# A change to a kernel

A Trainium2 kernel in raw Bass. Each change is traced through the code before it is run; then its result is given, and at the end why.

## The inputs

From the reference program:

~~~python
kernel_name = 'mk_prb_d1_jaxref_r8_989fe9'
_drawn_inputs = setup_inputs
def setup_inputs(seed: int=0):
    np.random.seed(seed)
    _w = jnp.asarray
    def _L0_attn_setup():
        import jax, jax.numpy as jnp
        import numpy as np
        H = 16
        TOPK_RATIO = 0.05
        LN_EPS = 1e-05
        def _layernorm(t, gamma, beta):
            mu = t.mean(-1, keepdims=True)
            var = t.var(-1, keepdims=True)
            return (t - mu) * jax.lax.rsqrt(var + LN_EPS) * gamma + beta
        key = jax.random.key(seed)
        ks = jax.random.split(key, 4)
        B, N, C = (2, 256, 128)
        x = jax.random.normal(ks[0], (B, N, C), dtype=jnp.float32)
        Wqkv = jax.random.normal(ks[1], (3 * C, C), dtype=jnp.float32) * (1.0 / np.sqrt(C))
        Wproj = jax.random.normal(ks[2], (C, C), dtype=jnp.float32) * (1.0 / np.sqrt(C))
        return {'x': x, 'Wqkv': Wqkv, 'bqkv': jnp.zeros((3 * C,), jnp.float32), 'q_gamma': jnp.ones((C // H,), jnp.float32), 'q_beta': jnp.zeros((C // H,), jnp.float32), 'k_gamma': jnp.ones((C // H,), jnp.float32), 'k_beta': jnp.zeros((C // H,), jnp.float32), 'alpha': jnp.full((H,), 0.5, jnp.float32), 'Wproj': Wproj, 'bproj': jnp.zeros((C,), jnp.float32)}
    _L0_attn_in = _L0_attn_setup()
    def _L0_ffn_setup():
        import jax, jax.numpy as jnp
        import numpy as np
        NUM_OPS, B, T, D = (8, 8, 64, 128)
        key = jax.random.key(seed)
        k1, k2, k3, k4 = jax.random.split(key, 4)
        x = jax.random.normal(k1, (B, T, D), dtype=jnp.float32)
        W = jax.random.normal(k2, (NUM_OPS, D, D), dtype=jnp.float32) * 0.02
        b = jnp.zeros((NUM_OPS, D), dtype=jnp.float32)
        logits = 0.001 * jax.random.normal(k3, (NUM_OPS,), dtype=jnp.float32)
        u = jax.random.uniform(k4, (NUM_OPS,), dtype=jnp.float32, minval=1e-06, maxval=1.0 - 1e-06)
        return {'x': x, 'W': W, 'b': b, 'logits': logits, 'u': u}
    _L0_ffn_in = _L0_ffn_setup()
    _d = {'L0_attn_x': _L0_attn_in['x'], 'L0_attn_Wqkv': _L0_attn_in['Wqkv'], 'L0_attn_bqkv': _L0_attn_in['bqkv'], 'L0_attn_q_gamma': _L0_attn_in['q_gamma'], 'L0_attn_q_beta': _L0_attn_in['q_beta'], 'L0_attn_k_gamma': _L0_attn_in['k_gamma'], 'L0_attn_k_beta': _L0_attn_in['k_beta'], 'L0_attn_alpha': _L0_attn_in['alpha'], 'L0_attn_Wproj': _L0_attn_in['Wproj'], 'L0_attn_bproj': _L0_attn_in['bproj'], 'L0_ffn_W': _L0_ffn_in['W'], 'L0_ffn_b': _L0_ffn_in['b'], 'L0_ffn_logits': _L0_ffn_in['logits'], 'L0_ffn_u': _L0_ffn_in['u']}
    _x0 = _d['L0_attn_x']
    _d['L0_attn_x'] = jax.random.normal(jax.random.fold_in(jax.random.key(seed), 1), (32, 256, 128), dtype=_x0.dtype)
    del _x0
    return _d
def setup_inputs(seed=0):
    import zlib
    import numpy as np
    out = dict(_drawn_inputs(seed))
    spreads = {'L0_attn_bqkv': (0.0, 0.1),
     'L0_attn_q_gamma': (1.0, 0.2),
     'L0_attn_q_beta': (0.0, 0.1),
     'L0_attn_k_gamma': (1.0, 0.2),
     'L0_attn_k_beta': (0.0, 0.8),
     'L0_attn_alpha': (0.5, 0.6),
     'L0_attn_bproj': (0.0, 0.1),
     'L0_ffn_b': (0.0, 0.1)}
    factors = {}
    for name, (base, spread) in spreads.items():
        noise = np.random.default_rng([zlib.crc32(name.encode()), seed]).standard_normal(out[name].shape)
        drawn = base * np.exp(spread * noise) if base else spread * noise
        out[name] = jnp.asarray(drawn.astype(out[name].dtype))
    for name, factor in factors.items():
        out[name] = (out[name] * factor).astype(out[name].dtype)
    return out
~~~

## The kernel

This version passes the check below. Parts that the changes do not touch are left out, as marked.

~~~python
from contextlib import ExitStack
import numpy as np
import concourse.bass as bass
from concourse import mybir
F32 = mybir.dt.float32
BF16 = mybir.dt.bfloat16
ALU = mybir.AluOpType
ACT = mybir.ActivationFunctionType
AX_X = mybir.AxisListType.X
P = 128
H = 16
D = 8
C = H * D
N = 256
NT = N // P
TOPK = max(1, int(N * 0.05))
LN_EPS = 1e-5
# ... lines 18 to 20 left out
UNITS = H // 2
TILES = 4
QUADS = H // 4
VW = 32
VA = D + 1
REMOVED = -1.0
HUGE = float(2 ** 40)
PARTS = 3
SLOTS = [(0, 0), (0, 1), (0, 2), (1, 0), (1, 1), (1, 2), (2, 0), (2, 1)]
ROWS = len(SLOTS) * D
POOL_TILES = 3
def wait(engine, semaphore, value):
    if isinstance(value, int) and value <= 0:
        return None
    return engine.wait_ge(semaphore, value)
def wait_alone(engine, semaphore, value, passed):
    w = wait(engine, semaphore, value)
    if w is not None:
        w.then_inc(passed, 1)
def build(nc, x, Wqkv, bqkv, q_gamma, q_beta, k_gamma, k_beta, alpha, Wproj, bproj, W, bW, logits, u, y):
    B = x.shape[0]
    OPS = W.shape[0]
    assert x.shape[1:] == (N, C) and 2 * ROWS == P
    scratch = nc.dram_tensor("part_slots", (2, H * ROWS, N), BF16, kind="Internal").ap()
    x_t = x.rearrange("b (t p) c -> b p t c", p=P)
    y_t = y.rearrange("b (t p) c -> b p t c", p=P)
    def exists(batch):
        return not isinstance(batch, int) or 0 <= batch < B
    with ExitStack() as ctx:
# ... lines 50 to 55 left out
        ident = sb("ident", [P, P])
        minus_huge = sb("minus_huge", [P, P], BF16)
        own_head = sb("own_head", [P, H, VA])
        ones_row = sb("ones_row", [1, P])
        w_in = sb("w_in", [P, 4, P])
        w_qk = sb("w_qk", [P, 2 * C])
        w_v = sb("w_v", [P, C])
        w_proj = sb("w_proj", [P, C])
        w_mean = sb("w_mean", [P, 2 * H])
        b_row = sb("b_row", [1, 3 * C])
# ... lines 66 to 83 left out
        xnT = sb("xnT", [P, 2, N])
        qk_sq = sb("qk_sq", [P, NT * 2 * C])
        qk_raw = sb("qk_raw", [P, NT * 2 * C])
        qk_ss = sb("qk_ss", [P, NT * 2 * H])
        qk_ln = sb("qk_ln", [P, NT * 2 * H])
        qk_rstd = sb("qk_rstd", [P, NT * 2 * H])
        qk_a = sb("qk_a", [P, NT * 2 * C])
        qk_b = sb("qk_b", [P, NT * 2 * C])
        qkn = sb("qkn", [P, NT * 2 * C])
        qkT = sb("qkT", [P, 2, N])
        residue = sb("residue", [P, 2, 2, N])
        part = sb("part", [P, PARTS, 2, N], BF16)
# ... lines 96 to 103 left out
        v_aug = sb("v_aug", [P, 2, NT, H, VW])
        kv = sb("kv", [P, H, VA])
        qfT = sb("qfT", [P, N])
# ... lines 107 to 109 left out
        base = sb("base", [P, 2, NT, C])
        top8 = sb("top8", [P, 2, TILES, 8])
        drop8 = sb("drop8", [P, 2, TILES, 8])
        e8 = sb("e8", [P, 2, TILES, 8])
        next8 = sb("next8", [P, 4, TILES, 8])
        rest = sb("rest", [P, TILES, N])
        negmax = sb("negmax", [P, 2, TILES])
        e = sb("e", [P, 4, TILES, N])
        below = sb("below", [P, 4, TILES, N], BF16)
        kept = sb("kept", [P, 4, 2, NT, N])
        z = sb("z", [P, 2, NT, H])
        oT = sb("oT", [P, 2, QUADS, N])
        den = sb("den", [P, 3, NT, H])
        o_sparse = sb("o_sparse", [P, NT, C])
        o_sum = sb("o_sum", [P, NT, C])
        osT = sb("osT", [P, N])
        proj = sb("proj", [P, NT, C])
        out_sb = sb("out_sb", [P, NT, C])
        score_ps = ps("score_ps", [P, 2, 2, NT, N])
        turn_ps = ps("turn_ps", [P, 2, NT, N])
        pv_ps = ps("pv_ps", [P, 512])
        work_ps = ps("work_ps", [P, 512])
        names = """const_loaded w_loaded x_loaded y_stored pool_const pool_step setup_v setup_a setup_p gate_step
# ... lines 133 to 136 left out
            n_step qkn_ready w_qkT qkT_copied part_ready residue_ready slots_written slots_loaded
            dmax_ready dsub_ready dexp_ready dsum_ready drec_ready feat_ready
            w_v_ready v_copied w_kv kv_ready w_qfT qfT_copied w_lin linz_step lin_ready
            w_ffn ffn_copied base_ready
            w_turn den_step osp_ready osum_ready w_osT osT_copied w_proj_ready proj_copied
            y_ready""".split()
# ... lines 143 to 155 stand in the diff
        def _(sp):
            for i, src in enumerate((Wqkv[0:P], Wqkv[P:2 * P], Wqkv[2 * P:3 * P], Wproj)):
                sp.dma_start(w_in[:, i, :], src).then_inc(s["w_loaded"], 16)
            for b in range(2):
                sp.dma_start(x_sb[:, b], x_t[b]).then_inc(s["x_loaded"], 16)
            sp.dma_start(b_row[:, :], bqkv.rearrange("(o c) -> o c", o=1)).then_inc(s["const_loaded"], 16)
            sp.dma_start(b_out[:, :], bproj.rearrange("(o c) -> o c", o=1)).then_inc(s["const_loaded"], 16)
            for i, (g_in, b_in) in enumerate(((q_gamma, q_beta), (k_gamma, k_beta))):
                sp.dma_start(gamma_in[:, i, :], g_in.partition_broadcast(P)).then_inc(s["const_loaded"], 16)
                sp.dma_start(beta_in[:, i, :], b_in.partition_broadcast(P)).then_inc(s["const_loaded"], 16)
            sp.dma_start(mix[:, 0, :], alpha.partition_broadcast(P)).then_inc(s["const_loaded"], 16)
            sp.dma_start(gate[:, 0, :], logits.partition_broadcast(P)).then_inc(s["const_loaded"], 16)
            sp.dma_start(gate[:, 1, :], u.partition_broadcast(P)).then_inc(s["const_loaded"], 16)
            sp.dma_start(w_ops[:, :, :], W.rearrange("o d e -> d o e")).then_inc(s["const_loaded"], 16)
# ... lines 170 to 175 stand in the diff
                if exists(it + 1):
                    wait_alone(sp, s["slots_loaded"], 32 * (it + 1), s["waits_passed"])
                    for p in range(PARTS):
                        wait_alone(sp, s["part_ready"], PARTS * (it + 1) + p + 1, s["waits_passed"])
                        for slot, parts in enumerate(SLOTS):
                            for side in range(2):
                                if parts[side] == p:
                                    dst = scratch[side].rearrange("(h s d) n -> s h d n", h=H, d=D)[slot]
                                    sp.dma_start(dst, part[:, p, side, :]).then_inc(s["slots_written"], 16)
                    wait_alone(sp, s["slots_written"], 16 * 2 * len(SLOTS) * (it + 2), s["waits_passed"])
                    wait_alone(sp, s["scores_ready"], UNITS * it, s["waits_passed"])
# ... lines 187 to 195 stand in the diff
        def _(pool):
            def select(out, op, fill, base_, pattern, mult, n):
                pool.wait_ge(s["pool_step"], n)
                return nc.gpsimd.affine_select(out=out, in_=out, compare_op=op, fill=fill, base=base_,
                                               pattern=pattern, channel_multiplier=mult)
# ... lines 201 to 203 left out
            nc.gpsimd.memset(ones_row[:], 1.0).then_inc(s["pool_const"], 1)
            nc.gpsimd.memset(v_aug[:], 0.0).then_inc(s["pool_step"], 1)
            select(ident[:], ALU.not_equal, 1.0, 0, [[-1, P]], 1, 4).then_inc(s["pool_const"], 1)
            select(minus_huge[:], ALU.not_equal, -HUGE, 0, [[-1, P]], 1, 4).then_inc(s["pool_const"], 1)
            select(own_head[:], ALU.is_ge, 0.0, 0, [[-D, H], [0, VA]], 1, 4).then_inc(s["pool_step"], 1)
# ... lines 209 to 214 stand in the diff
                return ap.rearrange("p (t f) -> p t f", t=NT)
            def heads(ap):
# ... lines 217 to 226 stand in the diff
                            wait_alone(pool, s["next_ready"], TILES * (g - 2) + t + 1, s["waits_passed"])
# ... lines 228 to 283 stand in the diff
            step = [0]
            def setup(ins):
                step[0] += 1
                ins.then_inc(s["setup_p"], 1)
# ... lines 288 to 304 left out
            def stage_gate():
# ... lines 306 to 308 left out
                for i in range(OPS):
                    last = nc.vector.memset(gate[:, 4, i:i + 1], float(OPS - i))
# ... lines 311 to 325 left out
                nc.vector.tensor_tensor(b_out[:], b_out[:], b_sel[:], ALU.add).then_inc(s["setup_v"], 1)
# ... lines 327 to 330 left out
                wait_alone(dve, semaphore, value, s["waits_passed"])
            def body(it, par):
                nxt = 1 - par
# ... lines 334 to 342 left out
                def following(u_, t):
                    alone(s["rest_ready"], TILES * (it * UNITS + u_ - 1) + t + 1)
                    nc.vector.max(next8[:, (u_ - 1) % 4, t, :], rest[:, t, :]).then_inc(s["next_ready"], 1)
                def extra(u_, k):
                    if u_ == 0 and k == 0 and exists(it + 1):
# ... lines 348 to 360 stand in the diff
                            nc.vector.tensor_scalar(lin_z[:, 0], w[:, :, :, D], Z_EPS, None,
                                                    ALU.add).then_inc(s["linz_step"], 1)
                        if k == 2:
                            dve.wait_ge(s["linz_step"], 3 * it + 1)
# ... lines 365 to 370 left out
                        if k == 4:
                            dve.wait_ge(s["linz_step"], 3 * it + 3)
                            nc.vector.tensor_tensor(
                                lin[:, par].rearrange("p t (h d) -> p (t h) d", d=D),
                                work_ps[:, 0:NT * H * VA].rearrange("p (g e) -> p g e", e=VA)[:, :, 0:D],
                                lin_z[:, 2].rearrange("p t h -> p (t h)").unsqueeze(2).to_broadcast([P, NT * H, D]),
                                ALU.mult).then_inc(s["lin_ready"], 1)
                    if u_ == 3 and k == 0 and exists(it + 1):
# ... lines 379 to 387 stand in the diff
                            nc.vector.scalar_tensor_tensor(out=den[:, 0, t], in0=z[:, nxt, t], scalar=SUM_EPS,
                                                           in1=w[:, :, D], op0=ALU.mult,
                                                           op1=ALU.add).then_inc(s["den_step"], 1)
# ... lines 391 to 393 left out
                        if k == 3:
                            dve.wait_ge(s["den_step"], n + 2)
                            nc.vector.tensor_tensor(den[:, 2, t], den[:, 1, t], mix[:, 2, :],
                                                    ALU.mult).then_inc(s["den_step"], 1)
                        if k == 4:
                            dve.wait_ge(s["den_step"], n + 3)
# ... lines 400 to 411 stand in the diff
                    if u_ == 5 and exists(it + 1):
                        if k == 5:
# ... lines 414 to 423 stand in the diff
                            nc.vector.tensor_scalar(xn[:, t], x_sb[:, par, t], x_mv[:, t, 0:1], x_rstd[:, t:t + 1],
                                                    ALU.subtract, ALU.mult).then_inc(s["xn_ready"], 1)
                if isinstance(it, int) and it == -1:
# ... lines 427 to 463 left out
        def _(act):
# ... lines 465 to 469 left out
            def stage_gate():
                act.wait_ge(s["setup_v"], 6)
                nc.scalar.activation(gate[:, 9, :], gate[:, 3, :], ACT.Exp,
                                     accum_out=gate[:, 5, 0:1]).then_inc(s["gate_step"], 1)
# ... lines 474 to 478 left out
            def body(it, par):
                nxt = 1 - par
                if isinstance(it, int) and it == -1:
                    stage_gate()
                for u_ in range(UNITS):
                    g = it * UNITS + u_
                    if exists(it if u_ >= 2 else it - 1):
                        r = (u_ - 2) % 4
                        act.wait_ge(s["next_ready"], TILES * (g - 1))
# ... lines 488 to 493 stand in the diff
                        nc.scalar.copy(ffn[:], work_ps[:, 0:NT * C].rearrange("p (t c) -> p t c", t=NT)).then_inc(
                            s["ffn_copied"], 1)
                    if u_ == 0 and exists(it + 1):
                        act.wait_ge(s["ss_ready"], it + 2)
                        nc.scalar.activation(qk_ln[:], qk_ss[:], ACT.Ln, scale=1.0 / D,
                                             bias=LN_EPS).then_inc(s["qk_logged"], 1)
# ... lines 500 to 526 stand in the diff
                        for side, factor in enumerate((1.0 / SCORE_SCALE, 1.0)):
                            nc.scalar.activation(dst[:, :, side, :], sub[:, :, side, :], ACT.Exp,
                                                 scale=factor).then_inc(s["dexp_ready"], 1)
                    if u_ == 5 and exists(it + 2):
                        act.wait_ge(s["x_mean"], NT * (it + 3))
                        nc.scalar.activation(x_ln[:], x_mv[:, :, 1], ACT.Ln, bias=LN_EPS).then_inc(
                            s["x_logged"], 1)
                        act.wait_ge(s["x_logged"], it + 3)
                        nc.scalar.activation(x_rstd[:], x_ln[:], ACT.Exp, scale=-0.5).then_inc(
                            s["x_rstd_ready"], 1)
# ... lines 537 to 581 stand in the diff
            mm = nc.tensor.matmul
            pe.wait_ge(s["w_loaded"], 16 * 4)
            pe.wait_ge(s["pool_const"], 6)
            for i in range(4):
                last = nc.tensor.transpose(work_ps[:, i * P:(i + 1) * P], w_in[:, i, :], ident[:])
            last.then_inc(s["w_xT"], 1)
            def body(it, par):
                nxt = 1 - par
                def scores(u_):
                    g1 = it * UNITS + u_ + 1
                    side, v_ = (par, u_ + 1) if u_ < UNITS - 1 else (nxt, 0)
# ... lines 593 to 595 left out
                    for t in range(TILES):
                        hh, nt = t // 2, t % 2
                        rows = slice(ROWS * hh, ROWS * (hh + 1))
                        last = mm(score_ps[:, v_ % 2, hh, nt, :], q_slots[rows, side, v_, nt * P:(nt + 1) * P],
                                  k_slots[rows, side, v_, :], start=True, stop=True)
                    last.then_inc(s["scores_ready"], 1)
                def turn(u_):
                    g2 = it * UNITS + u_ - 3
                    r = (u_ - 3) % 4
                    pe.wait_ge(s["below_pool"], POOL_TILES * (g2 + 1))
                    pe.wait_ge(s["below_act"], (TILES - POOL_TILES) * (g2 + 1))
                    for hh in range(2):
                        wait(pe, s["turn_copied"], 2 * (g2 - 1) + hh + 1)
                        for nt in range(NT):
                            t = 2 * hh + nt
                            for mc in range(NT):
                                dst = turn_ps[:, hh, mc, nt * P:(nt + 1) * P]
                                keys = slice(mc * P, (mc + 1) * P)
                                mm(dst, e[:, r, t, keys], ident[:], start=True, stop=False, is_transpose=True)
                                last = mm(dst, below[:, r, t, keys], minus_huge[:], start=False, stop=True)
                        last.then_inc(s["turn_ready"], 1)
                def product(u_):
                    quad = it * QUADS + (u_ - 5) // 2
                    side = par if u_ >= 5 else nxt
# ... lines 620 to 625 stand in the diff
                            last = mm(pv_ps[32 * j:32 * (j + 1), 0:N], v_aug[:, side, mc, 4 * q + j, :],
# ... lines 627 to 637 stand in the diff
                            mm(dst, xnT[:, par, t * P:(t + 1) * P], w_sel[:], start=True, stop=False)
                            last = mm(dst, ones_row[:], b_out[:], start=False, stop=True)
# ... lines 640 to 730 stand in the diff
          "L0_ffn_logits", "L0_ffn_u"]
def kernel(**inputs):
    import concourse.bacc as bacc
# ... lines 734 to 745 left out
~~~

## The check

Each version is built for the chip and then run in the instruction-level simulator with its race detector on. The run must end, and the outputs must be finite and agree with the reference within bounds. A version can fail by a data race, a semaphore race, a deadlock, NaN or inf, wrong values, a read of memory that it has not written, or a refusal by the build. The simulator fills memory that was never written with NaN and refuses most reads of bytes that still belong to an earlier tile.

## Change 1, to the kernel above

~~~diff
--- before.py
+++ after.py
@@ -143,13 +143,13 @@
         s = {n: sem(n) for n in names}
         block = ctx.enter_context(nc.Block())
         def iterations(engine, body):
-            for it in (-2, -1, 0):
+            first, last = 2, B - 2
+            for it in range(-2, first):
                 body(it, it % 2)
-            last = B - 4
-            with engine.Fori(1, last, 2) as i:
-                body(i, 1)
-                body(i + 1, 0)
-            for it in range(last + 1, B + 1):
+            with engine.Fori(first, last - 1, 2) as i:
+                body(i, 0)
+                body(i + 1, 1)
+            for it in range(last, B + 2):
                 body(it, it % 2)
         assert B % 2 == 0 and B >= 6
         @block.sync
@@ -170,6 +170,9 @@
             sp.dma_start(b_ops[:, :, :], bW.rearrange("(a o) e -> a o e", a=1)).then_inc(s["const_loaded"], 16)
             def body(it, par):
                 nxt = 1 - par
+                if exists(it - 2):
+                    wait_alone(sp, s["y_ready"], it - 1, s["waits_passed"])
+                    sp.dma_start(y_t[it - 2], out_sb[:]).then_inc(s["y_stored"], 16)
                 if exists(it + 2) and not (isinstance(it, int) and it < 0):
                     wait_alone(sp, s["base_ready"], it + 1, s["waits_passed"])
                     sp.dma_start(x_sb[:, par], x_t[it + 2]).then_inc(s["x_loaded"], 16)
@@ -187,9 +190,6 @@
                     for side, dst in enumerate((q_slots, k_slots)):
                         sp.dma_start(dst[:, nxt], scratch[side].rearrange("(g p) n -> p g n", p=P)).then_inc(
                             s["slots_loaded"], 16)
-                if exists(it - 1):
-                    wait_alone(sp, s["y_ready"], it, s["waits_passed"])
-                    sp.dma_start(y_t[it - 1], out_sb[:]).then_inc(s["y_stored"], 16)
             iterations(sp, body)
             sp.wait_ge(s["y_stored"], 16 * B)
         @block.gpsimd
@@ -209,6 +209,7 @@
             select(own_head[:], ALU.is_ge, 0.0, D - 1, [[D, H], [0, VA]], -1, 5).then_inc(s["pool_const"], 1)
             for par in range(2):
                 nc.gpsimd.memset(v_aug[:, par, :, :, D:VA], 1.0).then_inc(s["pool_const"], 1)
+            pool.wait_ge(s["setup_v"], 5)
             gb = gamma[:].rearrange("p a h d -> p (a h d)")
             bb = beta[:].rearrange("p a h d -> p (a h d)")
             def halves(ap):
@@ -217,10 +218,35 @@
                 return ap.rearrange("p (g d) -> p g d", d=D)
             def spread(ap):
                 return ap.unsqueeze(2).to_broadcast([P, NT * 2 * H, D])
+            def normalise(it, n):
+                if n == 0:
+                    pool.wait_ge(s["raw_ready"], it + 2)
+                    pool.wait_ge(s["qk_rstd_ready"], it + 2)
+                    nc.gpsimd.tensor_tensor(heads(qk_a[:]), heads(qk_raw[:]), spread(qk_rstd[:]),
+                                            ALU.mult).then_inc(s["n_step"], 1)
+                else:
+                    pool.wait_ge(s["n_step"], 2 * (it + 1) + n)
+                    dst, src, other, op, done = (
+                        (qk_b, qk_a, gb, ALU.mult, "n_step"), (qkn, qk_b, bb, ALU.add, "qkn_ready"))[n - 1]
+                    nc.gpsimd.tensor_tensor(halves(dst[:]), halves(src[:]),
+                                            other.unsqueeze(1).to_broadcast([P, NT, 2 * C]),
+                                            op).then_inc(s[done], 1)
+            def leave(it, p):
+                pool.wait_ge(s["part_ready"], PARTS * (it + 1) + p + 1)
+                if p == 0:
+                    pool.wait_ge(s["qkT_copied"], it + 2)
+                else:
+                    pool.wait_ge(s["residue_ready"], 2 * (it + 1) + 1)
+                src = qkT[:] if p == 0 else residue[:, 0]
+                nc.gpsimd.tensor_tensor(residue[:, p], src, part[:, p], ALU.subtract).then_inc(s["residue_ready"], 1)
             def body(it, par):
                 nxt = 1 - par
                 for u_ in range(UNITS):
                     g = it * UNITS + u_
+                    if u_ == 1 and exists(it + 1):
+                        normalise(it, 0)
+                    if u_ == 5 and exists(it + 1):
+                        leave(it, 1)
                     if exists(it if u_ >= 2 else it - 1):
                         r = (u_ - 2) % 4
                         for t in range(POOL_TILES):
@@ -228,56 +254,34 @@
                             nc.gpsimd.tensor_scalar(below[:, r, t, :], e[:, r, t, :],
                                                     next8[:, r, t, TOPK - 9:TOPK - 8], None,
                                                     ALU.is_lt).then_inc(s["below_pool"], 1)
-                    if u_ == 0 and exists(it + 1):
-                        pool.wait_ge(s["raw_ready"], it + 2)
-                        pool.wait_ge(s["qk_rstd_ready"], it + 2)
-                        nc.gpsimd.tensor_tensor(heads(qk_a[:]), heads(qk_raw[:]), spread(qk_rstd[:]),
-                                                ALU.mult).then_inc(s["n_step"], 1)
                     if u_ == 1 and exists(it + 1):
-                        pool.wait_ge(s["n_step"], 2 * (it + 1) + 1)
-                        if isinstance(it, int) and it == -1:
-                            pool.wait_ge(s["setup_v"], 1)
-                        nc.gpsimd.tensor_tensor(halves(qk_b[:]), halves(qk_a[:]),
-                                                gb.unsqueeze(1).to_broadcast([P, NT, 2 * C]),
-                                                ALU.mult).then_inc(s["n_step"], 1)
-                    if u_ == 1 and exists(it):
+                        normalise(it, 1)
+                    if u_ == 1 and exists(it - 2):
+                        pool.wait_ge(s["proj_copied"], it - 1)
+                        wait(pool, s["y_stored"], 16 * (it - 2))
+                        nc.gpsimd.tensor_tensor(out_sb[:], proj[:], base[:, par], ALU.add).then_inc(s["y_ready"], 1)
+                    if u_ == 2 and exists(it + 1):
+                        normalise(it, 2)
+                    if u_ == 2 and exists(it):
                         pool.wait_ge(s["ffn_copied"], it + 1)
                         wait(pool, s["y_ready"], it - 1)
                         nc.gpsimd.tensor_tensor(base[:, par], ffn[:], x_sb[:, par],
                                                 ALU.add).then_inc(s["base_ready"], 1)
-                    if u_ == 2 and exists(it + 1):
-                        pool.wait_ge(s["n_step"], 2 * (it + 1) + 2)
-                        nc.gpsimd.tensor_tensor(halves(qkn[:]), halves(qk_b[:]),
-                                                bb.unsqueeze(1).to_broadcast([P, NT, 2 * C]),
-                                                ALU.add).then_inc(s["qkn_ready"], 1)
                     if u_ == 3 and exists(it + 1):
                         pool.wait_ge(s["dmax_ready"], it + 2)
                         nc.gpsimd.tensor_tensor(heads(d_sub[:]), heads(qkn[:]), spread(d_max[:]),
                                                 ALU.subtract).then_inc(s["dsub_ready"], 1)
-                    if u_ in (3, 4) and exists(it + 1):
-                        p = u_ - 3
-                        pool.wait_ge(s["part_ready"], PARTS * (it + 1) + p + 1)
-                        if p == 0:
-                            pool.wait_ge(s["qkT_copied"], it + 2)
-                        else:
-                            pool.wait_ge(s["residue_ready"], 2 * (it + 1) + 1)
-                        src = qkT[:] if p == 0 else residue[:, 0]
-                        nc.gpsimd.tensor_tensor(residue[:, p], src, part[:, p],
-                                                ALU.subtract).then_inc(s["residue_ready"], 1)
-                    if u_ == 6 and exists(it - 1):
+                        leave(it, 0)
+                    if u_ == 7 and exists(it - 1):
                         pool.wait_ge(s["osp_ready"], NT * it)
                         pool.wait_ge(s["lin_ready"], it)
                         nc.gpsimd.tensor_tensor(o_sum[:], o_sparse[:], lin[:, nxt],
                                                 ALU.add).then_inc(s["osum_ready"], 1)
-                    if u_ == 6 and exists(it + 1):
+                    if u_ == 7 and exists(it + 1):
                         pool.wait_ge(s["drec_ready"], it + 2)
                         pool.wait_ge(s["dexp_ready"], 2 * (it + 2))
                         nc.gpsimd.tensor_tensor(heads(feat[:].rearrange("p t a c -> p (t a c)")), heads(d_exp[:]),
                                                 spread(d_rec[:]), ALU.mult).then_inc(s["feat_ready"], 1)
-                    if u_ == 7 and exists(it - 1):
-                        pool.wait_ge(s["proj_copied"], it)
-                        wait(pool, s["y_stored"], 16 * (it - 1))
-                        nc.gpsimd.tensor_tensor(out_sb[:], proj[:], base[:, nxt], ALU.add).then_inc(s["y_ready"], 1)
             iterations(pool, body)
         @block.vector
         def _(dve):
@@ -348,13 +352,13 @@
                         dve.wait_ge(s["sq_ready"], it + 2)
                         nc.vector.tensor_reduce(qk_ss[:], qk_sq[:].rearrange("p (g d) -> p g d", d=D), AX_X,
                                                 ALU.add).then_inc(s["ss_ready"], 1)
-                    if u_ == 1 and k == 2 and exists(it):
+                    if u_ == 2 and k == 1 and exists(it):
                         dve.wait_ge(s["w_kv"], it + 1)
                         if isinstance(it, int) and it == 0:
                             dve.wait_ge(s["pool_const"], 6)
                         nc.vector.tensor_tensor(kv[:], work_ps[:, 0:H * VA].rearrange("p (h e) -> p h e", e=VA),
                                                 own_head[:], ALU.mult).then_inc(s["kv_ready"], 1)
-                    if u_ == 2 and 1 <= k <= 4 and exists(it):
+                    if u_ == 5 and 1 <= k <= 4 and exists(it):
                         w = work_ps[:, 0:NT * H * VA].rearrange("p (t h e) -> p t h e", t=NT, e=VA)
                         if k == 1:
                             dve.wait_ge(s["w_lin"], it + 1)
@@ -379,9 +383,9 @@
                         dve.wait_ge(s["qkn_ready"], it + 2)
                         nc.vector.tensor_reduce(d_max[:], qkn[:].rearrange("p (g d) -> p g d", d=D), AX_X,
                                                 ALU.max).then_inc(s["dmax_ready"], 1)
-                    if u_ in (4, 5) and 1 <= k <= 4 and exists(it - 1):
-                        t = u_ - 4
-                        w = work_ps[:].rearrange("p (h e) -> p h e", e=VW)
+                    if u_ in (4, 6) and 1 <= k <= 4 and exists(it - 1):
+                        t = (u_ - 4) // 2
+                        w = pv_ps[:].rearrange("p (h e) -> p h e", e=VW)
                         n = 3 * (NT * (it - 1) + t)
                         if k == 1:
                             dve.wait_ge(s["w_turn"], NT * (it - 1) + t + 1)
@@ -400,12 +404,12 @@
                             nc.vector.tensor_tensor(o_sparse[:, t].rearrange("p (h d) -> p h d", d=D), w[:, :, 0:D],
                                                     den[:, 2, t].unsqueeze(2).to_broadcast([P, H, D]),
                                                     ALU.mult).then_inc(s["osp_ready"], 1)
-                    if u_ == 5 and exists(it + 2):
+                    if u_ == 4 and exists(it + 2):
                         if k == 0:
                             dve.wait_ge(s["x_loaded"], 16 * (it + 3))
                             for t in range(NT):
                                 nc.vector.bn_stats(stats[:, t], x_sb[:, par, t]).then_inc(s["x_stats"], 1)
-                        if k == 2:
+                        if k == 5:
                             alone(s["x_stats"], NT * (it + 3))
                             for t in range(NT):
                                 nc.vector.bn_aggr(x_mv[:, t], stats[:, t]).then_inc(s["x_mean"], 1)
@@ -414,10 +418,10 @@
                             dve.wait_ge(s["dexp_ready"], 2 * (it + 2))
                             nc.vector.tensor_reduce(d_sum[:], d_exp[:].rearrange("p (g d) -> p g d", d=D), AX_X,
                                                     ALU.add).then_inc(s["dsum_ready"], 1)
-                    if u_ == 6 and exists(it + 1) and k == 0:
+                    if u_ == 6 and exists(it + 1) and k == 5:
                         dve.wait_ge(s["dsum_ready"], it + 2)
                         nc.vector.reciprocal(d_rec[:], d_sum[:]).then_inc(s["drec_ready"], 1)
-                    if u_ == 6 and exists(it + 2) and k == 1:
+                    if u_ == 6 and exists(it + 2) and k == 0:
                         dve.wait_ge(s["x_rstd_ready"], it + 3)
                         wait(dve, s["w_xT"], it + 3)
                         for t in range(NT):
@@ -488,6 +492,51 @@
                         for t in range(POOL_TILES, TILES):
                             nc.scalar.activation(below[:, r, t, :], e[:, r, t, :], ACT.Relu, scale=-1.0,
                                                  bias=next8[:, r, t, TOPK - 9:TOPK - 8]).then_inc(s["below_act"], 1)
+                    if exists(it if u_ >= 3 else it - 1):
+                        wait(act, s["pv_ready"], it * QUADS + (u_ - 7) // 2 + 1)
+                        for hh in range(2):
+                            act.wait_ge(s["turn_ready"], 2 * (g - 3) + hh + 1)
+                            nc.scalar.activation(kept[:, (u_ - 3) % 4, hh], turn_ps[:, hh], ACT.Relu).then_inc(
+                                s["turn_copied"], 1)
+                    if u_ == 0 and exists(it - 2):
+                        act.wait_ge(s["w_osT"], it - 1)
+                        nc.scalar.copy(osT[:], work_ps[:, 0:N]).then_inc(s["osT_copied"], 1)
+                    if u_ == 1 and exists(it - 2):
+                        act.wait_ge(s["w_proj_ready"], it - 1)
+                        wait(act, s["y_ready"], it - 2)
+                        nc.scalar.copy(proj[:], work_ps[:, 0:NT * C].rearrange("p (t c) -> p t c", t=NT)).then_inc(
+                            s["proj_copied"], 1)
+                    if u_ == 3 and exists(it + 1):
+                        act.wait_ge(s["w_qkT"], it + 2)
+                        wait(act, s["residue_ready"], 2 * (it + 1))
+                        nc.scalar.copy(qkT[:], work_ps[:].rearrange("p (a n) -> p a n", a=2)).then_inc(
+                            s["qkT_copied"], 1)
+                        wait(act, s["slots_written"], 16 * 2 * len(SLOTS) * (it + 1))
+                        nc.scalar.copy(part[:, 0], work_ps[:].rearrange("p (a n) -> p a n", a=2)).then_inc(
+                            s["part_ready"], 1)
+                    if u_ == 6 and exists(it + 1):
+                        act.wait_ge(s["w_v_ready"], it + 2)
+                        nc.scalar.copy(v_aug[:, nxt, :, :, 0:D].rearrange("p t h d -> p (t h) d"),
+                                       work_ps[:, 0:NT * C].rearrange("p (g d) -> p g d", d=D)).then_inc(
+                                           s["v_copied"], 1)
+                    if exists(it):
+                        act.wait_ge(s["negmax_ready"], g + 1)
+                        if u_ == 0:
+                            wait(act, s["osp_ready"], NT * (it - 1))
+                        wait(act, s["turn_ready"], 2 * (g - 3))
+                        for t in range(TILES):
+                            nc.scalar.activation(e[:, u_ % 4, t, :], score_ps[:, u_ % 2, t // 2, t % 2, :], ACT.Exp,
+                                                 bias=negmax[:, u_ % 2, t:t + 1],
+                                                 accum_out=z[:, par, t % 2, 2 * u_ + t // 2:2 * u_ + t // 2 + 1]
+                                                 ).then_inc(s["exp_done"], 1)
+                        act.wait_ge(s["drop_ready"], g + 1)
+                        nc.scalar.activation(e8[:, u_ % 2], drop8[:, u_ % 2], ACT.Exp).then_inc(s["e8_ready"], 1)
+                    if u_ % 2 == 1 and exists(it if u_ >= 5 else it - 1):
+                        act.wait_ge(s["pv_ready"], it * QUADS + (u_ - 5) // 2 + 1)
+                        if u_ == 5:
+                            wait(act, s["w_turn"], NT * (it - 1))
+                        nc.scalar.copy(oT[:, par if u_ >= 5 else nxt, (u_ - 5) // 2 % 4], pv_ps[:, 0:N]).then_inc(
+                            s["pv_copied"], 1)
                     if u_ == 0 and exists(it):
                         act.wait_ge(s["w_ffn"], it + 1)
                         wait(act, s["base_ready"], it)
@@ -500,27 +549,14 @@
                         act.wait_ge(s["qk_logged"], it + 2)
                         nc.scalar.activation(qk_rstd[:], qk_ln[:], ACT.Exp, scale=-0.5).then_inc(
                             s["qk_rstd_ready"], 1)
-                    if u_ == 2 and exists(it):
+                    if u_ == 4 and exists(it):
                         act.wait_ge(s["w_qfT"], it + 1)
                         nc.scalar.copy(qfT[:], work_ps[:, 0:N]).then_inc(s["qfT_copied"], 1)
-                    if u_ == 3 and exists(it + 1):
-                        act.wait_ge(s["w_qkT"], it + 2)
-                        wait(act, s["residue_ready"], 2 * (it + 1))
-                        nc.scalar.copy(qkT[:], work_ps[:].rearrange("p (a n) -> p a n", a=2)).then_inc(
-                            s["qkT_copied"], 1)
-                        wait(act, s["slots_written"], 16 * 2 * len(SLOTS) * (it + 1))
-                        nc.scalar.copy(part[:, 0], work_ps[:].rearrange("p (a n) -> p a n", a=2)).then_inc(
-                            s["part_ready"], 1)
                     if u_ in (4, 5) and exists(it + 1):
                         p = u_ - 3
                         act.wait_ge(s["residue_ready"], 2 * (it + 1) + p)
                         nc.scalar.copy(part[:, p], residue[:, p - 1]).then_inc(s["part_ready"], 1)
                     if u_ == 4 and exists(it + 1):
-                        act.wait_ge(s["w_v_ready"], it + 2)
-                        nc.scalar.copy(v_aug[:, nxt, :, :, 0:D].rearrange("p t h d -> p (t h) d"),
-                                       work_ps[:, 0:NT * C].rearrange("p (g d) -> p g d", d=D)).then_inc(
-                                           s["v_copied"], 1)
-                    if u_ == 5 and exists(it + 1):
                         act.wait_ge(s["dsub_ready"], it + 2)
                         sub = d_sub[:].rearrange("p (t a c) -> p t a c", t=NT, a=2)
                         dst = d_exp[:].rearrange("p (t a c) -> p t a c", t=NT, a=2)
@@ -537,45 +573,11 @@
                     if u_ == 6 and exists(it + 2):
                         act.wait_ge(s["w_xT"], it + 4)
                         nc.scalar.copy(xnT[:, par], work_ps[:, 0:N]).then_inc(s["xT_copied"], 1)
-                    if u_ == 7 and exists(it - 1):
-                        act.wait_ge(s["w_osT"], it)
-                        nc.scalar.copy(osT[:], work_ps[:, 0:N]).then_inc(s["osT_copied"], 1)
                     if u_ == 7 and exists(it + 2):
                         act.wait_ge(s["w_qk_ready"], it + 3)
                         nc.scalar.activation(qk_sq[:], work_ps[:], ACT.Square).then_inc(s["sq_ready"], 1)
                         wait(act, s["n_step"], 2 * (it + 2))
                         nc.scalar.copy(qk_raw[:], work_ps[:]).then_inc(s["raw_ready"], 1)
-                    if exists(it if u_ >= 3 else it - 1):
-                        wait(act, s["pv_ready"], it * QUADS + (u_ - 7) // 2 + 1)
-                        for hh in range(2):
-                            act.wait_ge(s["turn_ready"], 2 * (g - 3) + hh + 1)
-                            nc.scalar.activation(kept[:, (u_ - 3) % 4, hh], turn_ps[:, hh], ACT.Relu).then_inc(
-                                s["turn_copied"], 1)
-                    if exists(it):
-                        act.wait_ge(s["negmax_ready"], g + 1)
-                        if u_ == 0:
-                            wait(act, s["osp_ready"], NT * (it - 1))
-                        wait(act, s["turn_ready"], 2 * (g - 3))
-                        for t in range(TILES):
-                            nc.scalar.activation(e[:, u_ % 4, t, :], score_ps[:, u_ % 2, t // 2, t % 2, :], ACT.Exp,
-                                                 bias=negmax[:, u_ % 2, t:t + 1],
-                                                 accum_out=z[:, par, t % 2, 2 * u_ + t // 2:2 * u_ + t // 2 + 1]
-                                                 ).then_inc(s["exp_done"], 1)
-                        act.wait_ge(s["drop_ready"], g + 1)
-                        nc.scalar.activation(e8[:, u_ % 2], drop8[:, u_ % 2], ACT.Exp).then_inc(s["e8_ready"], 1)
-                    quad = it * QUADS + (u_ - 5) // 2
-                    if u_ % 2 == 1 and exists(it if u_ >= 5 else it - 1):
-                        act.wait_ge(s["pv_ready"], quad + 1)
-                        side = par if u_ >= 5 else nxt
-                        if u_ == 5:
-                            wait(act, s["w_turn"], NT * (it - 1))
-                        nc.scalar.copy(oT[:, side, (u_ - 5) // 2 % 4], pv_ps[:, 0:N]).then_inc(
-                            s["pv_copied"], 1)
-                    if u_ == 7 and exists(it - 1):
-                        act.wait_ge(s["w_proj_ready"], it)
-                        wait(act, s["y_ready"], it - 1)
-                        nc.scalar.copy(proj[:], work_ps[:, 0:NT * C].rearrange("p (t c) -> p t c", t=NT)).then_inc(
-                            s["proj_copied"], 1)
             iterations(act, body)
         @block.tensor
         def _(pe):
@@ -620,6 +622,8 @@
                     q = (u_ - 5) // 2 % 4
                     pe.wait_ge(s["turn_copied"], 4 * (quad + 1))
                     wait(pe, s["pv_copied"], quad)
+                    if u_ >= 5:
+                        wait(pe, s["osp_ready"], NT * (it - 1) + (u_ - 3) // 2)
                     for mc in range(NT):
                         for j in range(4):
                             v_ = 2 * q + j // 2
@@ -627,11 +631,54 @@
                                       kept[:, v_ % 4, j % 2, mc, :], start=(mc == 0), stop=(mc == NT - 1),
                                       tile_position=(0, 32 * j))
                     last.then_inc(s["pv_ready"], 1)
-                def jobs(u_):
+                def sums(u_):
+                    t = (u_ - 4) // 2
+                    pe.wait_ge(s["pv_copied"], QUADS * it + (t if exists(it) else 0))
+                    for q in range(QUADS):
+                        last = nc.tensor.transpose(pv_ps[:, q * P:(q + 1) * P],
+                                                   oT[:, nxt, q, t * P:(t + 1) * P], ident[:])
+                    last.then_inc(s["w_turn"], 1)
+                def early(u_):
+                    if u_ == 0 and exists(it - 2):
+                        pe.wait_ge(s["osum_ready"], it - 1)
+                        wait(pe, s["raw_ready"], it + 2 if exists(it + 1) else 0)
+                        for t in range(NT):
+                            last = nc.tensor.transpose(work_ps[:, t * P:(t + 1) * P], o_sum[:, t, :], ident[:])
+                        last.then_inc(s["w_osT"], 1)
+                    if u_ == 1 and exists(it - 2):
+                        pe.wait_ge(s["osT_copied"], it - 1)
+                        wait(pe, s["ffn_copied"], it + 1 if exists(it) else 0)
+                        for t in range(NT):
+                            last = mm(work_ps[:, t * C:(t + 1) * C], osT[:, t * P:(t + 1) * P], w_proj[:],
+                                      start=True, stop=True)
+                        last.then_inc(s["w_proj_ready"], 1)
+                    if u_ == 3 and exists(it + 1):
+                        wait(pe, s["kv_ready"], it + 1)
+                        pe.wait_ge(s["qkn_ready"], it + 2)
+                        for side in range(2):
+                            for t in range(NT):
+                                last = nc.tensor.transpose(
+                                    work_ps[:, side * N + t * P:side * N + (t + 1) * P],
+                                    qkn[:, (2 * t + side) * C:(2 * t + side + 1) * C], ident[:])
+                        last.then_inc(s["w_qkT"], 1)
+                    if u_ == 5 and exists(it):
+                        pe.wait_ge(s["qfT_copied"], it + 1)
+                        for t in range(NT):
+                            last = mm(work_ps[:, t * H * VA:(t + 1) * H * VA], qfT[:, t * P:(t + 1) * P],
+                                      kv[:].rearrange("p h e -> p (h e)"), start=True, stop=True)
+                        last.then_inc(s["w_lin"], 1)
+                    if u_ == 6 and exists(it + 1):
+                        wait(pe, s["part_ready"], PARTS * (it + 1) + 1)
+                        wait(pe, s["lin_ready"], it + 1)
+                        for t in range(NT):
+                            dst = work_ps[:, t * C:(t + 1) * C]
+                            mm(dst, xnT[:, nxt, t * P:(t + 1) * P], w_v[:], start=True, stop=False)
+                            last = mm(dst, ones_row[:], b_row[:, 2 * C:3 * C], start=False, stop=True)
+                        last.then_inc(s["w_v_ready"], 1)
+                def late(u_):
                     if u_ == 0 and exists(it):
-                        pe.wait_ge(s["raw_ready"], it + 1)
-                        wait(pe, s["raw_ready"], it + 2 if exists(it + 1) else 0)
-                        wait(pe, s["proj_copied"], it - 1)
+                        pe.wait_ge(s["raw_ready"], it + 2 if exists(it + 1) else it + 1)
+                        wait(pe, s["osT_copied"], it - 1)
                         pe.wait_ge(s["setup_v"], 7)
                         for t in range(NT):
                             dst = work_ps[:, t * C:(t + 1) * C]
@@ -640,91 +687,45 @@
                         last.then_inc(s["w_ffn"], 1)
                     if u_ == 1 and exists(it):
                         pe.wait_ge(s["ffn_copied"], it + 1)
+                        wait(pe, s["proj_copied"], it - 1)
                         pe.wait_ge(s["feat_ready"], it + 1)
                         for t in range(NT):
                             last = mm(work_ps[:, 0:H * VA], feat[:, t, 1, :], v_aug[:, par, t, :, 0:VA],
                                       start=(t == 0), stop=(t == NT - 1))
                         last.then_inc(s["w_kv"], 1)
-                    if u_ == 2 and exists(it):
+                    if u_ == 4 and exists(it):
                         pe.wait_ge(s["kv_ready"], it + 1)
+                        wait(pe, s["part_ready"], PARTS * (it + 1) + 1 if exists(it + 1) else 0)
                         for t in range(NT):
                             last = nc.tensor.transpose(work_ps[:, t * P:(t + 1) * P], feat[:, t, 0, :], ident[:])
                         last.then_inc(s["w_qfT"], 1)
-                        pe.wait_ge(s["qfT_copied"], it + 1)
-                        for t in range(NT):
-                            last = mm(work_ps[:, t * H * VA:(t + 1) * H * VA], qfT[:, t * P:(t + 1) * P],
-                                      kv[:].rearrange("p h e -> p (h e)"), start=True, stop=True)
-                        last.then_inc(s["w_lin"], 1)
-                    if u_ == 3:
-                        if exists(it + 1):
-                            wait(pe, s["lin_ready"], it + 1)
-                            pe.wait_ge(s["qkn_ready"], it + 2)
-                            for side in range(2):
-                                for t in range(NT):
-                                    last = nc.tensor.transpose(
-                                        work_ps[:, side * N + t * P:side * N + (t + 1) * P],
-                                        qkn[:, (2 * t + side) * C:(2 * t + side + 1) * C], ident[:])
-                            last.then_inc(s["w_qkT"], 1)
-                    if u_ == 4 and exists(it + 1):
-                        wait(pe, s["part_ready"], PARTS * (it + 1) + 1)
-                        for t in range(NT):
-                            dst = work_ps[:, t * C:(t + 1) * C]
-                            mm(dst, xnT[:, nxt, t * P:(t + 1) * P], w_v[:], start=True, stop=False)
-                            last = mm(dst, ones_row[:], b_row[:, 2 * C:3 * C], start=False, stop=True)
-                        last.then_inc(s["w_v_ready"], 1)
-                    if u_ in (4, 5) and exists(it - 1):
-                        t = u_ - 4
-                        if t == 0:
-                            pe.wait_ge(s["pv_copied"], QUADS * it)
-                            wait(pe, s["lin_ready"], it + 1 if exists(it) else 0)
-                            wait(pe, s["proj_copied"], 0 if exists(it) else it - 1)
-                            wait(pe, s["v_copied"], it + 2 if exists(it + 1) else 0)
-                        else:
-                            pe.wait_ge(s["osp_ready"], NT * (it - 1) + 1)
-                        for q in range(QUADS):
-                            last = nc.tensor.transpose(work_ps[:, q * P:(q + 1) * P],
-                                                       oT[:, nxt, q, t * P:(t + 1) * P], ident[:])
-                        last.then_inc(s["w_turn"], 1)
                     if u_ == 6 and exists(it + 2):
                         pe.wait_ge(s["xn_ready"], NT * (it + 3))
                         wait(pe, s["v_copied"], it + 2)
-                        wait(pe, s["osp_ready"], NT * it)
                         wait(pe, s["xT_copied"], it + 3)
                         for t in range(NT):
                             last = nc.tensor.transpose(work_ps[:, t * P:(t + 1) * P], xn[:, t, :], ident[:])
                         last.then_inc(s["w_xT"], 1)
-                    if u_ == 7:
-                        if exists(it - 1):
-                            pe.wait_ge(s["osum_ready"], it)
-                            wait(pe, s["xT_copied"], it + 4 if exists(it + 2) else 0)
-                            for t in range(NT):
-                                last = nc.tensor.transpose(work_ps[:, t * P:(t + 1) * P], o_sum[:, t, :], ident[:])
-                            last.then_inc(s["w_osT"], 1)
-                        if exists(it + 2):
-                            pe.wait_ge(s["xT_copied"], it + 4)
-                            wait(pe, s["osT_copied"], it)
-                            if isinstance(it, int) and it == -2:
-                                pe.wait_ge(s["setup_v"], 1)
-                            for t in range(NT):
-                                dst = work_ps[:, t * 2 * C:(t + 1) * 2 * C]
-                                mm(dst, xnT[:, par, t * P:(t + 1) * P], w_qk[:], start=True, stop=False)
-                                last = mm(dst, ones_row[:], b_row[:, 0:2 * C], start=False, stop=True)
-                            last.then_inc(s["w_qk_ready"], 1)
-                        if exists(it - 1):
-                            pe.wait_ge(s["osT_copied"], it)
-                            wait(pe, s["raw_ready"], it + 3 if exists(it + 2) else 0)
-                            for t in range(NT):
-                                last = mm(work_ps[:, t * C:(t + 1) * C], osT[:, t * P:(t + 1) * P], w_proj[:],
-                                          start=True, stop=True)
-                            last.then_inc(s["w_proj_ready"], 1)
+                    if u_ == 7 and exists(it + 2):
+                        pe.wait_ge(s["xT_copied"], it + 4)
+                        if isinstance(it, int) and it == -2:
+                            pe.wait_ge(s["setup_v"], 1)
+                        for t in range(NT):
+                            dst = work_ps[:, t * 2 * C:(t + 1) * 2 * C]
+                            mm(dst, xnT[:, par, t * P:(t + 1) * P], w_qk[:], start=True, stop=False)
+                            last = mm(dst, ones_row[:], b_row[:, 0:2 * C], start=False, stop=True)
+                        last.then_inc(s["w_qk_ready"], 1)
                 for u_ in range(UNITS):
+                    if exists(it if u_ >= 3 else it - 1):
+                        turn(u_)
+                    early(u_)
+                    if u_ % 2 == 1 and exists(it if u_ >= 5 else it - 1):
+                        product(u_)
+                    if u_ in (4, 6) and exists(it - 1):
+                        sums(u_)
+                    late(u_)
                     if exists(it if u_ < UNITS - 1 else it + 1):
                         scores(u_)
-                    if u_ % 2 == 1 and exists(it if u_ >= 5 else it - 1):
-                        product(u_)
-                    if exists(it if u_ >= 3 else it - 1):
-                        turn(u_)
-                    jobs(u_)
             iterations(pe, body)
 _NAMES = ["L0_attn_x", "L0_attn_Wqkv", "L0_attn_bqkv", "L0_attn_q_gamma", "L0_attn_q_beta", "L0_attn_k_gamma",
           "L0_attn_k_beta", "L0_attn_alpha", "L0_attn_Wproj", "L0_attn_bproj", "L0_ffn_W", "L0_ffn_b",
~~~

### Trace

1. The hunks in order.
- `iterations`: first = 2, last = B - 2, tail up to B + 1.
- sync: the store of y moves to the top of the body and to batch it - 2.
- pool: a `setup_v` wait; `normalise` and `leave` helpers; `qk_a`, `residue` for p = 1, `base`, `o_sum`, `feat`, `out_sb` at new units.
- vector: `kv` at u_ 2, lin at 5, den/o_sparse at 4 and 6 reading `pv_ps` instead of `work_ps`; x statistics at 4.
- scalar: the `kept`, `e` and `oT` copies move up; `osT` and `proj` copies move to u_ 0 and 1 of it - 2; `v_copied` moves to 6.
- tensor: `jobs` becomes `sums` (on `pv_ps`), `early` and `late`; `product` gains an `osp_ready` wait; turn now precedes scores.

2. Loop bounds. B = 32. The head runs -2..1; `Fori(2, 29, 2)` gives i = 2..28, bodies 2..29; the tail runs 30..33. No batch is skipped, the parities match, and the largest dynamic it + 2 is 31. At it = 2, `y_t[it - 2]` is batch 0. The final `y_stored` wait of 16 * 32 is met: the store at it = 33 is batch 31.

3. Order of writers on the single bank `work_ps`. A middle trip, it = 10:
- osT (u_ 0): `raw_ready` 12, made by the scalar copy at u_ 7 of it = 9.
- ffn: `osT_copied` 9.
- proj: `ffn_copied` 11.
- kv: `proj_copied` 9.
- qkT: `kv_ready` 11.
- qfT: `part_ready` 34.
- lin: `qfT_copied` 11.
- v: `part_ready` 34 and `lin_ready` 11.
- xT: `v_copied` 12.
- qk: `xT_copied` 14.
Each writer waits for its predecessor's reader, so the steady state closes.

4. `work_ps` at the end. At it = 32 the osT transpose has `raw_ready` 0 and waits `osum_ready` 31. The last reader is DVE's lin at it = 31, u_ 5. Pool's `o_sum` there waits `osp_ready` 62, which DVE raises at u_ 6, after lin on its strict FIFO. At it = 33 the osT transpose waits `osum_ready` 32; pool passed `proj_copied` 31 at it = 32, u_ 1, before that `o_sum`, so the previous proj copy is finished. Closed.

5. Can the engines wait in a circle? At u_ 0 the scalar engine wants `turn_ready`, then `w_osT`; the tensor engine issues turn(0), then osT, whose inputs come from u_ 7 of the previous trip. At u_ 3, `w_qkT` needs `qkn_ready` (pool u_ 2) and `kv_ready` (DVE u_ 2). Pool's `leave(it, 1)` at u_ 5 needs `part_ready` 3(it + 1) + 2, from the scalar engine at u_ 4. `w_xT` at u_ 6 needs `xn` (DVE u_ 6, k 0), which needs `x_rstd_ready` from scalar u_ 5, which needs `x_mean` from DVE u_ 4. No cycle appears in printed lines. Who raises `setup_v` to 5 is in left-out lines and is not guessed at.

6. `base` and `out_sb`. `out_sb` at u_ 1 reads `base[:, par]` of batch it - 2; the new `base[:, par]` at u_ 2 follows `wait(pool, s["y_ready"], it - 1)`. `out_sb` is rewritten only after `y_stored` 16 * (it - 2). Both close.

7. `pv_ps` in the steady state. At it = 10, sums(4), t = 0, waits `pv_copied` 40, that is all quads of batches up to 9. Product at u_ 5 (quad 40) waits `pv_copied` 40 and `osp_ready` 2 * 9 + 1 = 19, which is the end of DVE's reads for t = 0. sums(6), t = 1, waits `pv_copied` 41, the scalar copy of quad 40. Product at u_ 7 waits `osp_ready` 20 and `pv_copied` 41. Every overwrite follows the last reader. Thus t = 1 is protected from DVE's t = 0 reads because product(5) stands between the two sums and carries the `osp_ready` wait.

8. Does that protection exist on every trip that runs sums? Sums run under `if u_ in (4, 6) and exists(it - 1)`, so also at it = 32. Product at u_ 5 needs `exists(it)`, which is false for 32. The wait in sums is `QUADS * it + (t if exists(it) else 0)`, so it is 128 for both t = 0 and t = 1.

9. The tensor queue at it = 32 between the two sums, line by line:
- u_ 4: after sums(4), `late` needs exists(32) and scores need exists(32): nothing.
- u_ 5: turn needs exists(32); lin needs exists(32); product and scores need exists(32): nothing.
- u_ 6: turn nothing; v needs exists(33): nothing. Then sums(6).
So four transposes that fill `pv_ps` columns 0..511 and raise `w_turn` to 63 are followed directly by four more into the same columns, behind `pv_copied` 128, already satisfied.

10. What reads the first four? DVE at u_ 4, k 1 waits `w_turn` >= 2 * 31 + 1 = 63, reads `w[:, :, D]` of `pv_ps` into `den[:, 0, 0]`, and at k 4 reads `w[:, :, 0:D]` into `o_sparse[:, 0]`, only then raising `osp_ready` to 63. The tensor engine has no wait on `osp_ready`, `den_step` or any other DVE semaphore between the two groups. The deleted code had exactly that for t = 1: `pe.wait_ge(s["osp_ready"], NT * (it - 1) + 1)`. The new u_ 5 product wait replaces it only where batch it exists.

11. Could another path order them? `pv_copied` 128 comes from the scalar copy at it = 32, u_ 3, before either sums group, so it cannot follow DVE's t = 0 read. The DVE wait for 63 orders its read after the first group, not before the second. Both accesses cover the same bank and all four quadrants; the Trainium skill's PSUM page says that a matmul write beside a VectorE read on one bank × quadrant is a collision, and that hardware does not arbitrate. The DVE read therefore has no order against the second transpose group.

12. Remaining places, briefly. `kv`, written at u_ 2, follows `w_kv`, issued after the previous lin matmul on the tensor queue. `v_aug[:, nxt]` at u_ 6 follows product(3) on the tensor queue through `w_v_ready`. `feat` at pool u_ 7 follows `drec_ready` from DVE u_ 6, which comes after lin and so after the qfT transpose. `oT[:, par]` at u_ 5 waits `w_turn` NT * (it - 1), past the sums of batch it - 2. None of these adds a fault.

13. Weighing. The steady state holds and no deadlock was traced. The fault sits in the drain trip it = 32: the t = 1 transposes overwrite `pv_ps` while nothing makes them wait for DVE's t = 0 reads. It does not depend on timing for the missing order, since no chain exists on any schedule. Wrong values for the last batch's first half would be the numerical effect, but a race detector meets the unordered pair first. Forecast: the run fails with a data race on `pv_ps`.

Verdict before the run: it fails with a data race (chance of passing: 4 in 100).

### Result

The version failed with a data race.

~~~text
PsumBankConflict: PSUM bank conflict (core 0): DVE READ(pv_ps) and the earlier PE WRITE(pv_ps) both use PSUM bank 6, partitions 0-31, and nothing orders them: the earlier instruction is PE instruction #7296 and engine DVE is only synchronized with PE instructions through #7292.
Prior Instruction I-6460 :  PE Matmult out=[dt.float32@pv_ps_set+384:[[512, 128], [1, 128]]] in=[dt.float32@ident_set:[[128, 128], [1, 128]], dt.float32@oT_set+1920:[[2048, 128], [1, 128]]] start_tensor_calc=True stop_tensor_calc=True is_transpose=True tile_size=(128, 128) tile_position=(0, 0)  update:S[w_turn]++1
Current Instruction I-3109 : DVE TensorScalarPtr wait:S[w_turn]>=63 out=[dt.float32@den_set:[[96, 128], [1, 16]]] in=[dt.float32@z_set+32:[[64, 128], [1, 16]], 0.00000001, dt.float32@pv_ps_set+8:[[512, 128], [32, 16]]] op0=AluOpType.mult reverse0=False op1=AluOpType.add reverse1=False apply_transpose=False is_tensor_scalar_addr=False is_scalar_tensor_tensor=True is_tensor_tensor_scan=False negate_second_output=False  update:S[den_step]++1
~~~

## Trying a fix

Steps 9 and 10 found it: PE #7296, a transpose from sums(6), writes `pv_ps` while DVE's `w_turn` >= 63 read covers only #7292. With product(5) absent at it = 32, the t = 1 sums must themselves wait for `osp_ready` 63, the deleted `jobs` wait.

~~~diff
--- before.py
+++ after.py
@@ -635,4 +635,6 @@
                     t = (u_ - 4) // 2
                     pe.wait_ge(s["pv_copied"], QUADS * it + (t if exists(it) else 0))
+                    if t == 1:
+                        pe.wait_ge(s["osp_ready"], NT * (it - 1) + 1)
                     for q in range(QUADS):
                         last = nc.tensor.transpose(pv_ps[:, q * P:(q + 1) * P],
~~~

DVE raises `osp_ready` to 63 after its last t = 0 read, and that read needs only the first group, so the wait orders the overwrite without a circle. In trips with product(5) the same count is already passed. The increment to 64 follows the second transpose group and hence the wait. No later sums or product reuse the bank. The remaining risk is a second fault in the drain or in left-out lines that this conflict hid. Chance of passing: 88 in 100.

The patched version passed the check.

The pass confirms that the wait closes the drain trip in the simulator, and it shows no second fault there; the patched version was not run on a chip. It cures the fault and keeps the whole change. Where `product(5)` exists, its own wait already covers the count, so the new one adds no order there. At `it = 32` it gives up only the overlap that was the fault. The printed code shows no other place to mend.

## Why change 1 failed

A transpose may overwrite `pv_ps` only after DVE's last read of the group before it; a wait for the scalar engine's copies made before that group says nothing of that read. The rule is one of data order and also of the bank. Before the change, the t = 1 branch of `jobs` carried the wait itself, under the same condition as its transposes, so it ran on every trip on which they ran.

A chip would be exposed too: the Trainium skill's PSUM page says that a TensorE write at the same time as a VectorE access of one bank × quadrant raises `PSUM_COLLISION` and gives wrong reads; a late read would also find t = 1 data. Not run on a chip.

The trace in hindsight. The forecast was right. Steps 8 to 11 decided it, and they hold: the missing product and the count of 128 that serves both sums are what the run bore out. Recounted: 63 for `w_turn` and `osp_ready`, 128 for `pv_copied`, 19 and 20 in the trip `it = 10`, and the `work_ps` chain of step 3 all agree with the code. Step 5 left the `setup_v` count of 5 open because its lines are left out; the pass of the patched version settles that it is met in the simulator. The trace named no second fault, and the patched version showed none.

To carry over. When a wait moves from a writer of a shared buffer, such as a PSUM bank, into another job that merely stands between two writes, check the first trips and the drain trips: list each job's `exists` condition and look for a trip where the writers run and the job carrying the wait does not.
